# A change to a kernel

A Trainium2 kernel in raw Bass. Each change is traced through the code before it is run; then its result is given, and at the end why.

## The inputs

From the reference program:

~~~python
kernel_name = 'mk_lm_tower_d2_tok_ids512_r4_52d6c5'
~~~

The reference program's inputs, by name, type and shape:

~~~text
x: int32 [4, 1024]
mask_BS_i1_0: int32 [4, 1024]
L0_tok_tok_emb: float32 [8000, 128]
L0_tok_pos_emb: float32 [1024, 128]
L0_tok_Wq: float32 [2, 128, 128]
L0_tok_Wk: float32 [2, 128, 128]
L0_tok_Wv: float32 [2, 128, 128]
L0_tok_Wo: float32 [2, 128, 128]
L0_tok_bo: float32 [2, 128]
L0_tok_ln1_g: float32 [2, 128]
L0_tok_ln1_b: float32 [2, 128]
L0_tok_ln2_g: float32 [2, 128]
L0_tok_ln2_b: float32 [2, 128]
L0_tok_W1: float32 [2, 128, 512]
L0_tok_b1: float32 [2, 512]
L0_tok_W2: float32 [2, 512, 128]
L0_tok_b2: float32 [2, 128]
L0_attn_gamma: float32 [128]
L0_attn_beta: float32 [128]
L0_attn_w_xyz: float32 [128, 384]
L0_attn_b_xyz: float32 [384]
L0_attn_w_end: float32 [128, 128]
L0_attn_b_end: float32 [128]
L0_ffn_Wr: float32 [8, 128]
L0_ffn_W1: float32 [8, 512, 128]
L0_ffn_W2: float32 [8, 128, 512]
L1_attn_Wq: float32 [128, 128]
L1_attn_Wk: float32 [128, 64]
L1_attn_Wv: float32 [128, 64]
L1_ffn_gate_w: float32 [128, 16]
L1_ffn_gate_b: float32 [16]
L1_ffn_shared_w1: float32 [128, 192]
L1_ffn_shared_b1: float32 [192]
L1_ffn_shared_w2: float32 [96, 128]
L1_ffn_shared_b2: float32 [128]
L1_ffn_shared_act: float32 [5]
L1_ffn_expert_w1: float32 [16, 128, 192]
L1_ffn_expert_b1: float32 [16, 192]
L1_ffn_expert_w2: float32 [16, 96, 128]
L1_ffn_expert_b2: float32 [16, 128]
L1_ffn_expert_act: float32 [16, 5]
~~~

## The kernel

This version passes the check below. Parts that the changes do not touch are left out, as marked.

~~~python
from contextlib import ExitStack
import numpy as np
import concourse.bass as bass
from concourse import mybir
F32 = mybir.dt.float32
BF16 = mybir.dt.bfloat16
I32 = mybir.dt.int32
ALU = mybir.AluOpType
ACT = mybir.ActivationFunctionType
AX_X = mybir.AxisListType.X
P = 128
B, T = 4, 1024
N = B * T
CH = 512
NCH = N // CH
H, HD = 8, 16
U = B * H
VOCAB = 8000
LAYERS = 2
FF = 512
FB = FF // P
E0 = 8
E1 = 16
I1 = 96
WIN = 16
EPS = 1e-5
CREDIT = 4
SLOTS = 4
BIG = 3.0e38
OUTSIDE = -1.0e30
MASKED = -4.0e9
MASK_PARTS = (-3992977408.0, -7012352.0, -10240.0)
SCALE = 0.25
Q_PARTS = (0, 0, 1, 1, 0, 2)
K_PARTS = (0, 1, 0, 1, 2, 0)
STACK = 16 * len(Q_PARTS)
def geometry(mode):
    if mode == "window":
        qt, nt, pad = P - 2 * WIN, 12, WIN
        return dict(mode=mode, qt=qt, nt=nt, pad=pad, nq=qt * nt, nk=qt * (nt - 1) + P,
                               q_chunks=[(0, 384), (384, 384), (768, 384)],
                               k_chunks=[(0, 400), (400, 400), (800, 384)],
                               score_rows=STACK + 3, steps=3)
    return dict(mode=mode, qt=P, nt=T // P, pad=0, nq=T, nk=T,
                           q_chunks=[(0, CH), (CH, CH)], k_chunks=[(0, CH), (CH, CH)],
                           score_rows=STACK, steps=T // P)
def geometries():
    out = {}
    before = dict(calls=0, mx=0, red=0, sc=0, items=0, qk=0, chain=0)
# ... lines 50 to 65 left out
def max_steps(g):
    if g["mode"] == "window":
        return [(4 * s, 0, CH) for s in range(3)]
    out = []
    for t in range(g["nt"]):
        end = (t + 1) * P if g["mode"] == "causal" else T
        out += [(t, k0, min(CH, end - k0)) for k0 in range(0, end, CH)]
    return out
def at(n, step=1):
    return (n + CREDIT) * step
def build(nc, A):
    with ExitStack() as ctx:
        def sb(name, shape, dt=F32):
            return ctx.enter_context(nc.sbuf_tensor(name, shape, dt))
        credited = []
        def sem(name):
            return ctx.enter_context(nc.semaphore(name))
        def sems(prefix, names, dma=()):
            made = {}
            for n in list(names) + list(dma):
                made[n] = sem(f"{prefix}_{n}")
                credited.append((made[n], 16 if n in dma else 1))
            return made
        def scratch(name, shape, dt=F32):
            return nc.dram_tensor(name, shape, dt, kind="Internal").ap()
# ... lines 91 to 123 left out
        WORK = 20 * 1024 - 256
# ... lines 125 to 127 left out
            def take(shape, dt=F32, parts=P):
                n = int(np.prod(shape))
                words = n if dt in (F32, I32) else (n + 1) // 2
                v = work[0:parts, used[0]:used[0] + words]
                used[0] += words
                assert used[0] <= WORK, used[0]
                if dt != F32:
                    v = v.bitcast(dt)
                if len(shape) == 2:
                    v = v.rearrange("p (a b) -> p a b", a=shape[0])
                if len(shape) == 3:
                    v = v.rearrange("p (a b c) -> p a b c", a=shape[0], b=shape[1])
                return v
            return take
        bank = ctx.enter_context(nc.psum_tensor("bank", [P, 8, CH], F32))
# ... lines 143 to 148 left out
        s_settled = sem("settled")
        GEO = geometries()
# ... lines 151 to 153 left out
        def settled(eng):
            eng.sem_inc(s_settled, 1)
        def phase_end(eng, name, l=0):
            if name == "em":
                k = 1
            elif name in layer_phases:
                k = l * len(layer_phases) + (2 + layer_phases.index(name))
            else:
                k = 2 + LAYERS * len(layer_phases) + late_phases.index(name)
            settled(eng)
            eng.drain().then_inc(s_phase, 1)
            eng.wait_ge(s_phase, 5 * k)
            settled(eng)
        EM = sems("em", ["idx_f", "idx_T", "idx", "posed", "turned", "copied", "chain"], ["misc"])
        gathered = [sem("gathered0"), sem("gathered1")]
        take = area()
# ... lines 170 to 177 left out
        def em_sp(sp):
            sp.dma_start(em_tok, A["x"].rearrange("b (t p) -> (b t) p", p=P)).then_inc(EM["misc"], 16)
            sp.dma_start(em_pos, A["pos"].rearrange("(t p) d -> p t d", p=P)).then_inc(EM["misc"], 16)
# ... lines 181 to 193 left out
        def em_pe(pe):
            pe.wait_ge(EM["idx_f"], at(5))
            pe.transpose(bank[:, 7, 0:32], em_f, ident[0:32, 0:32]).then_inc(EM["idx_T"], 1)
            with pe.Fori(0, B) as b:
                for t in range(T // P):
                    g, n = t % 2, b * (T // P) + t
                    pe.wait_ge(EM["posed"], at(n + 1))
                    pe.wait_ge(EM["copied"], at(n + 1 - 2))
                    pe.transpose(bank[:, g, 0:P], em_sum[g], ident[:, :]).then_inc(EM["turned"], 1)
# ... lines 203 to 219 left out
        def em_act(act):
            with act.Fori(0, B) as b:
                for t in range(T // P):
                    g, n = t % 2, b * (T // P) + t
                    act.wait_ge(EM["turned"], at(n + 1))
                    act.activation(xT[:, bass.ds(n * P, P)], bank[:, g, 0:P], ACT.Copy).then_inc(EM["copied"], 1)
        LR = 4
        take = area()
# ... lines 228 to 232 left out
        LN_NAMES = ["mean", "cent", "sq", "var", "log", "rstd", "vr", "vrr", "newton", "raw", "norm", "done"]
# ... lines 234 to 246 left out
        def ln_pool(pool, S, base):
            with pool.Fori(0, NCH // LR) as i:
                for g in range(LR):
                    n = base + LR * i + g
                    t = ln_t[:, g, :]
                    pool.wait_ge(S["vr"], at(n + 1))
                    pool.tensor_tensor(t, t, ln_r[:, g, :], ALU.mult).then_inc(S["vrr"], 1)
                    pool.wait_ge(S["vrr"], at(n + 1))
                    settled(pool)
                    pool.tensor_scalar(t, t, -0.5, 1.5, ALU.mult, ALU.add).then_inc(S["newton"], 1)
        def ln_dve(v, S, base, src, gained=None):
            with v.Fori(0, NCH // LR) as i:
                for g in range(LR):
# ... lines 260 to 265 left out
                for g in range(LR):
# ... lines 267 to 269 left out
                    v.scalar_tensor_tensor(out=ln_t[:, g, :], in0=bank[:, LR + g, :], scalar=EPS,
                                           in1=ln_r[:, g, :], op0=ALU.add, op1=ALU.mult).then_inc(S["vr"], 1)
                    if gained is not None:
                        v.wait_ge(S["done"], at(gained + LR * i + g + 1 - LR))
                    v.tensor_tensor(ln_n[:, g, :], ln_c[:, g, :], ln_r[:, g, :], ALU.mult).then_inc(S["raw"], 1)
                for g in range(LR):
                    c, n = LR * i + g, base + LR * i + g
                    v.wait_ge(S["newton"], at(n + 1))
                    v.wait_ge(S["raw"], at(n + 1))
                    out = hT[:, bass.ds(c * CH, CH)] if gained is None else ln_n[:, g, :]
                    v.tensor_tensor(out, ln_n[:, g, :], ln_t[:, g, :], ALU.mult).then_inc(S["norm"], 1)
        def ln_act(act, S, base, gain):
            settled(act)
            act.preload_act_table_set("natural_log_exp_and_others")
            with act.Fori(0, NCH // LR) as i:
# ... lines 285 to 289 left out
                for g in range(LR):
# ... lines 291 to 293 left out
                    act.activation(ln_r[:, g, :], bank[:, LR + g, :], ACT.Ln,
                                   bias=eps_t[:, 0:1]).then_inc(S["log"], 1)
                for g in range(LR):
                    n = base + LR * i + g
                    act.wait_ge(S["log"], at(n + 1))
                    act.activation(ln_r[:, g, :], ln_r[:, g, :], ACT.Exp, scale=-0.5).then_inc(S["rstd"], 1)
                if gain is not None:
                    for g in range(LR):
                        act.wait_ge(S["norm"], at(base + LR * i + g + 1))
                        act.activation(hT[:, bass.ds((LR * i + g) * CH, CH)], ln_n[:, g, :], ACT.Identity,
                                       bias=gain[1], scale=gain[0]).then_inc(S["done"], 1)
        def qkv_buffers(g):
            take = area()
# ... lines 307 to 321 left out
        QB = {m: qkv_buffers(GEO[m]) for m in GEO}
        QK_NAMES = ["h", "mm", "evac", "q", "k", "chain", "m"]
        QK_DMA = ["stored", "mask", "mrows", "rope"]
        def qkv_items(g):
            items = [("q", c, w) for c, w in g["q_chunks"]] + [("k", c, w) for c, w in g["k_chunks"]]
            return items + [("v", t, 4) for t in range(0, g["nt"], 4)]
        def qkv_pool(pool, S, l, g):
            R = QB[g["mode"]]
# ... lines 330 to 343 left out
        def qkv_pe(pe, S, l, g, wq, wk, wv, wq2=None, wk2=None, bv=None):
            R = QB[g["mode"]]
# ... lines 346 to 369 left out
        def qkv_act(act, S, l, g, bq=0.0, bk=0.0):
            R = QB[g["mode"]]
# ... lines 372 to 391 left out
        def qkv_dve(v, S, l, g):
            R = QB[g["mode"]]
# ... lines 394 to 400 left out
                def link(ins):
                    ins.then_inc(S["chain"], 1)
                    count[0] += 1
                    v.wait_ge(S["chain"], at(base + count[0]))
# ... lines 405 to 433 left out
        def qkv_sp(sp, S, l, g):
            R = QB[g["mode"]]
# ... lines 436 to 440 left out
            with sp.Fori(0, B) as b:
# ... lines 442 to 447 left out
                for j, part in enumerate(Q_PARTS):
                    sp.dma_start(q_stack[bass.ds(b * H, H), j * HD:(j + 1) * HD, 0:g["nq"]],
                                 R["qp"][:, part, 0:g["nq"]]).then_inc(S["stored"], 16)
                sp.wait_ge(S["q"], at(g["before"]["qk"] + (n + 1) * (n_q + n_k)))
                for j, part in enumerate(K_PARTS):
                    sp.dma_start(k_stack[bass.ds(b * H, H), j * HD:(j + 1) * HD, 0:g["nk"]],
                                 R["kp"][:, part, 0:g["nk"]]).then_inc(S["stored"], 16)
                if g["mode"] == "window":
                    for h in range(H):
# ... lines 457 to 464 left out
        def first(g, l):
            return (g["before"]["calls"] + l) * U
# ... lines 467 to 480 left out
        AB = {m: attn_buffers(GEO[m]) for m in GEO}
        AT_NAMES = ["init", "vpad", "mx", "red", "neg", "mt", "split", "sc", "exp", "pv", "oev", "chain"]
        AT_DMA = ["load0", "load1", "load2", "load3", "row0", "row1", "row2", "row3", "z0", "z1"]
        def slot_sem(S, kind, j):
            return {"load": [S["load0"], S["load1"], S["load2"], S["load3"]], "row": [S["row0"], S["row1"], S["row2"], S["row3"]],
                    "z": [S["z0"], S["z1"]]}[kind][j]
        def scrambled(scr):
            return scr.rearrange("u d t -> u (d t)").rearrange("u (s h r) -> u s h r", s=8, h=HD)
        def attn_sp(sp, S, l, g):
            R = AB[g["mode"]]
            def load(i, j):
                u, s = 4 * i + j, slot_sem(S, "load", j)
                rows = g["score_rows"]
                sp.dma_start(R["q"][0:STACK, j, 0:g["nq"]],
                             q_stack[bass.ds(u, 1), :, 0:g["nq"]].rearrange("u r t -> (u r) t")).then_inc(s, 16)
                sp.dma_start(R["k"][0:rows, j, 0:g["nk"]],
                             k_stack[bass.ds(u, 1), 0:rows, 0:g["nk"]].rearrange("u r t -> (u r) t")).then_inc(s, 16)
                sp.dma_start(R["vc"][:, j, 0:g["nt"], :].rearrange("p t d -> p (t d)"),
                             v_flat[bass.ds(u, 1), :, 0:g["nt"] * HD].rearrange("u p x -> (u p) x")).then_inc(s, 16)
            def row(i, j):
                s = slot_sem(S, "row", j)
                sp.wait_ge(S["split"], at(first(g, l) + 4 * i + j + 1))
                for x in range(3):
                    sp.dma_start(R["q"][g["score_rows"] + x:g["score_rows"] + x + 1, j, 0:g["nq"]],
                                 R["ap"][0:g["nt"], j, x, 0:g["qt"]]).then_inc(s, 16)
            def store(i, j):
                u = 4 * i + j
                sp.wait_ge(S["oev"], at(first(g, l) + u + 1))
                for x, dst in ((0, num_scr), (32, den_scr)):
                    if g["mode"] == "causal":
                        sp.dma_start(scrambled(dst)[bass.ds(u, 1), :, :, :].rearrange("u s h r -> (u h) s r"),
                                     R["z"][x:x + HD, j % 2, 0:T].rearrange("p (s r) -> p s r", s=8)
                                     ).then_inc(slot_sem(S, "z", j % 2), 16)
                        continue
                    sp.dma_start(dst[bass.ds(u, 1), :, :].rearrange("u d t -> (u d) t"),
                                 R["z"][x:x + HD, j % 2, 0:T]).then_inc(slot_sem(S, "z", j % 2), 16)
# ... lines 517 to 534 left out
        def attn_pool(pool, S, l, g):
            R = AB[g["mode"]]
# ... lines 537 to 548 left out
        def attn_pe(pe, S, l, g):
            R = AB[g["mode"]]
            MS = max_steps(g)
            NS = len(MS) + 1
# ... lines 553 to 577 left out
            def turn_max(i, j):
                u = first(g, l) + 4 * i + j
                pe.wait_ge(S["neg"], at(u + 1))
                pe.wait_ge(S["red"], at(g["before"]["red"] + (l * U + 4 * i + j) * NS + NS - 2))
                pe.transpose(bank[0:g["nt"], (j * NS + NS - 1) % 2, 0:g["qt"]], R["m"][0:g["qt"], j, 0:g["nt"]],
                             ident[0:g["qt"], 0:g["qt"]]).then_inc(S["mt"], 1)
# ... lines 584 to 658 left out
        def attn_act(act, S, l, g):
            R = AB[g["mode"]]
# ... lines 661 to 677 left out
        def attn_dve(v, S, l, g):
            R = AB[g["mode"]]
            MS = max_steps(g)
            NS = len(MS) + 1
            def maxima(i, j):
# ... lines 683 to 695 left out
                else:
                    v.tensor_reduce(R["m"][:, j, 0:g["nt"]], R["mh"][:, j, :, :], AX_X, ALU.max).then_inc(S["neg"], 1)
                v.wait_ge(S["mt"], at(u + 1))
                mt = bank[0:g["nt"], (j * NS + NS - 1) % 2, 0:g["qt"]]
                rest = R["a"][0:g["nt"], j, 0:g["qt"]]
                part = [R["ap"][0:g["nt"], j, x, 0:g["qt"]] for x in range(3)]
                v.tensor_scalar(part[0], mt, -1.0, None, ALU.mult).then_inc(S["chain"], 1)
                v.wait_ge(S["chain"], at(3 * u + 1))
                v.scalar_tensor_tensor(out=rest, in0=mt, scalar=-1.0, in1=part[0], op0=ALU.mult,
                                       op1=ALU.subtract).then_inc(S["red"], 1)
                v.wait_ge(S["red"], at(g["before"]["red"] + (l * U + 4 * i + j) * NS + NS))
                v.tensor_copy(part[1], rest).then_inc(S["chain"], 1)
                v.wait_ge(S["chain"], at(3 * u + 2))
                v.tensor_tensor(part[2], rest, part[1], ALU.subtract).then_inc(S["chain"], 1)
                v.wait_ge(S["chain"], at(3 * u + 3))
                v.sem_inc(S["split"], 1)
# ... lines 712 to 735 left out
        take = area()
# ... lines 737 to 741 left out
        OU_NAMES = ["log", "rec", "dr", "newton", "raw", "z", "mm", "x"]
        OU_DMA = ["in0", "in1"]
        def out_sp(sp, S, l, scramble=False):
            with sp.Fori(0, B) as b:
                for g in range(2):
# ... lines 747 to 758 left out
        def out_act(act, S, l):
            settled(act)
            act.preload_act_table_set("natural_log_exp_and_others")
            with act.Fori(0, B) as b:
                for g in range(2):
                    n = l * NCH + 2 * b + g
                    act.wait_ge(S["in0"] if g == 0 else S["in1"], at(2 * (l * B + b + 1), 16))
                    act.wait_ge(S["z"], at(n + 1 - 2))
                    act.activation(ou_r[:, g, :], ou_d[:, g, :], ACT.Ln).then_inc(S["log"], 1)
                    act.wait_ge(S["log"], at(n + 1))
                    act.activation(ou_r[:, g, :], ou_r[:, g, :], ACT.Exp, scale=-1.0).then_inc(S["rec"], 1)
        def out_pool(pool, S, l):
            with pool.Fori(0, B) as b:
                for g in range(2):
                    n = l * NCH + 2 * b + g
                    pool.wait_ge(S["rec"], at(n + 1))
                    pool.wait_ge(S["z"], at(n + 1 - 2))
                    pool.tensor_tensor(ou_t[:, g, :], ou_d[:, g, :], ou_r[:, g, :], ALU.mult).then_inc(S["dr"], 1)
                    pool.wait_ge(S["dr"], at(n + 1))
                    settled(pool)
                    pool.tensor_scalar(ou_t[:, g, :], ou_t[:, g, :], -1.0, 2.0, ALU.mult, ALU.add
                                       ).then_inc(S["newton"], 1)
        def out_dve(v, S, l, bias, project=True):
            def z(n, g):
                v.wait_ge(S["rec"], at(n + 1))
                v.wait_ge(S["mm"], at(n + 1 - 2))
                v.tensor_tensor(ou_z[:, g, :], ou_n[:, g, :], ou_r[:, g, :], ALU.mult).then_inc(S["raw"], 1)
                v.wait_ge(S["raw"], at(n + 1))
                v.wait_ge(S["newton"], at(n + 1))
                v.tensor_tensor(ou_z[:, g, :], ou_z[:, g, :], ou_t[:, g, :], ALU.mult).then_inc(S["z"], 1)
            def add(n, g, c):
                x = xT[:, bass.ds(c * CH, CH)]
                if project:
                    v.wait_ge(S["mm"], at(n + 1))
                    v.scalar_tensor_tensor(out=x, in0=bank[:, g, :], scalar=bias, in1=x, op0=ALU.add,
                                           op1=ALU.add).then_inc(S["x"], 1)
                else:
                    v.wait_ge(S["z"], at(n + 1))
                    v.tensor_tensor(x, x, ou_z[:, g, :], ALU.add).then_inc(S["mm"], 1)
            with v.Fori(0, B) as b:
                n = l * NCH + 2 * b
# ... lines 800 to 803 left out
        def out_pe(pe, S, l, wo):
            with pe.Fori(0, B) as b:
                for g in range(2):
                    n = l * NCH + 2 * b + g
                    pe.wait_ge(S["z"], at(n + 1))
                    pe.wait_ge(S["x"], at(n + 1 - 2))
                    pe.matmul(bank[:, g, :], wo, ou_z[:, g, :], start=True, stop=True).then_inc(S["mm"], 1)
        take = area()
        ff_r = take([2, FB, CH])
        FF_NAMES = ["up", "act", "down", "x"]
        def ffn_pe(pe, S, l):
            def up(c, g):
                for k in range(FB):
                    pe.wait_ge(S["act"], at((l * NCH + c) * FB + k + 1 - 4))
                    pe.matmul(bank[:, k, :], w_tok1[:, k * P:(k + 1) * P], hT[:, bass.ds(c * CH, CH)],
                              start=True, stop=True).then_inc(S["up"], 1)
            def down(c, g):
                pe.wait_ge(S["x"], at(l * NCH + c + 1 - 2))
                for k in range(FB):
                    pe.wait_ge(S["act"], at((l * NCH + c) * FB + k + 1))
                    last = pe.matmul(bank[:, 4 + g, :], w_tok2[:, k, :], ff_r[:, g, k, :],
                                     start=(k == 0), stop=(k == FB - 1))
                last.then_inc(S["down"], 1)
# ... lines 827 to 835 left out
        def ffn_act(act, S, l):
            with act.Fori(0, NCH // 2) as i:
                for g in range(2):
                    c = l * NCH + 2 * i + g
                    act.wait_ge(S["down"], at(c + 1 - 2))
                    for k in range(FB):
                        act.wait_ge(S["up"], at(c * FB + k + 1))
                        act.activation(ff_r[:, g, k, :], bank[:, k, :], ACT.Relu,
                                       bias=b1_tok[:, k:k + 1]).then_inc(S["act"], 1)
        def ffn_dve(v, S, l):
            with v.Fori(0, NCH // 2) as i:
                for g in range(2):
                    v.wait_ge(S["down"], at(l * NCH + 2 * i + g + 1))
                    x = xT[:, bass.ds((2 * i + g) * CH, CH)]
                    v.scalar_tensor_tensor(out=x, in0=bank[:, 4 + g, :], scalar=vec_tok[:, 5:6], in1=x,
                                           op0=ALU.add, op1=ALU.add).then_inc(S["x"], 1)
        NT_ = N // P
        take = area()
# ... lines 854 to 857 left out
        GA_NAMES = ["mm", "lg", "turn", "tok", "chain", "shift", "exp", "gates", "rows", "copied"]
        GA_DMA = ["out"]
        def gate_views(E):
            return [x[:, 0:NT_ * E].rearrange("p (t e) -> p t e", e=E) for x in ga_buf]
        def gate_pe(pe, S, E, wr):
# ... lines 863 to 876 left out
            for x in range(NT_ * E // P):
                last = pe.transpose(bank[:, 4, x * P:(x + 1) * P], ga_buf[5][:, x * P:(x + 1) * P], ident[:, :])
            last.then_inc(S["rows"], 1)
        def gate_act(act, S, E, bias):
            with act.Fori(0, NCH // 2) as i:
                for g in range(2):
                    n = 2 * i + g
                    act.wait_ge(S["mm"], at(n + 1))
                    act.wait_ge(S["turn"], at(n + 1 - 2))
                    act.activation(ga_l[0:E, g, :], bank[0:E, g, :], ACT.Identity, bias=bias).then_inc(S["lg"], 1)
            key = gate_views(E)[1]
            act.wait_ge(S["shift"], at(1))
            act.activation(key, key, ACT.Exp).then_inc(S["exp"], 1)
        def gate_dve(v, S, E):
            lt, key, order, first, second, w = gate_views(E)
            count = [0]
            def link(ins):
                ins.then_inc(S["chain"], 1)
                count[0] += 1
                v.wait_ge(S["chain"], at(count[0]))
            def wide(x):
                return x.unsqueeze(2).broadcast_to([P, NT_, E])
            def pick(one, source, top):
                link(v.tensor_reduce(top, source, AX_X, ALU.max))
                link(v.tensor_tensor(key, source, wide(top), ALU.is_equal))
                link(v.tensor_tensor(key, key, order, ALU.mult))
                link(v.tensor_reduce(ga_m[2], key, AX_X, ALU.max))
                link(v.tensor_tensor(one, order, wide(ga_m[2]), ALU.is_equal))
# ... lines 905 to 924 left out
            link(v.reciprocal(ga_m[3], ga_m[2]))
            v.tensor_tensor(w, key, wide(ga_m[3]), ALU.mult).then_inc(S["gates"], 1)
            v.wait_ge(S["rows"], at(1))
            n = NT_ * E // P
            v.tensor_copy(ga_out[:, 0:n, :], bank[:, 4, 0:n * P].rearrange("p (a b) -> p a b", a=n)
                          ).then_inc(S["copied"], 1)
        def gate_sp(sp, S, E, scr):
            sp.wait_ge(S["copied"], at(1))
            sp.dma_start(scr.rearrange("t e p -> (t e) p").rearrange("(x r) p -> r x p", r=P),
                         ga_out[:, 0:NT_ * E // P, :]).then_inc(S["out"], 16)
            sp.wait_ge(S["out"], at(1, 16))
        take = area()
# ... lines 937 to 939 left out
        MO_NAMES = ["up", "act", "down", "t", "x"]
        MO_DMA = ["g0", "g1", "g2", "g3"]
        def moe_sp(sp, S):
            with sp.Fori(0, NCH) as c:
                for e in range(E0):
                    sp.wait_ge(S["t"], at(c * E0 + e + 1 - 4))
                    sp.dma_start(mo_g[:, e % 4, :].rearrange("p (t q) -> p t q", t=4),
                                 g0_scr[bass.ds(c * 4, 4), e, :].partition_broadcast(P)
                                 ).then_inc([S["g0"], S["g1"], S["g2"], S["g3"]][e % 4], 16)
        def moe_pe(pe, S):
            def up(c, e):
                for k in range(FB):
                    pe.wait_ge(S["act"], at((c * E0 + e) * FB + k + 1 - 4))
                    pe.matmul(bank[:, k, :], w_e1[:, e, k * P:(k + 1) * P], hT[:, bass.ds(c * CH, CH)],
                              start=True, stop=True).then_inc(S["up"], 1)
            def down(c, e):
                n = c * E0 + e
                pe.wait_ge(S["t"], at(n + 1 - 2))
                for k in range(FB):
                    pe.wait_ge(S["act"], at(n * FB + k + 1))
                    last = pe.matmul(bank[:, 4 + e % 2, :], w_e2[:, e, k, :], mo_r[:, e % 2, k, :],
                                     start=(k == 0), stop=(k == FB - 1))
                last.then_inc(S["down"], 1)
# ... lines 963 to 974 left out
        def moe_act(act, S):
            settled(act)
            act.preload_act_table(ACT.Gelu)
            with act.Fori(0, NCH) as c:
                for e in range(E0):
                    n = c * E0 + e
                    act.wait_ge(S["down"], at(n + 1 - 2))
                    for k in range(FB):
                        act.wait_ge(S["up"], at(n * FB + k + 1))
                        act.activation(mo_r[:, e % 2, k, :], bank[:, k, :], ACT.Gelu).then_inc(S["act"], 1)
        def moe_dve(v, S):
            with v.Fori(0, NCH) as c:
                for e in range(E0):
                    n = c * E0 + e
                    v.wait_ge(S["down"], at(n + 1))
                    v.wait_ge([S["g0"], S["g1"], S["g2"], S["g3"]][e % 4], at(c * 2 + e // 4 + 1, 16))
                    v.wait_ge(S["x"], at(n + 1 - 2))
                    v.tensor_tensor(mo_t[:, e % 2, :], bank[:, 4 + e % 2, :], mo_g[:, e % 4, :],
                                    ALU.mult).then_inc(S["t"], 1)
                    v.wait_ge(S["t"], at(n + 1))
                    x = xT[:, bass.ds(c * CH, CH)]
                    v.tensor_tensor(x, x, mo_t[:, e % 2, :], ALU.add).then_inc(S["x"], 1)
        E2 = E1 + 1
        ROWS = E2 * I1
        KB = -(-ROWS // P)
        GB = E1 * I1 // P
        take = area()
        sw_wg = take([ROWS])
        sw_wu = take([ROWS])
        sw_w2 = take([KB, P])
        sw_p = take([7, KB])
        sw_c = take([2, KB])
        sw_n = take([2, KB])
        sw_eb = take([P])
        sw_cw = take([CH])
        sw_g = take([4, CH])
        sw_gt = take([3, CH])
        sw_gg = take([4, CH])
        sw_sg = take([3, CH])
        sw_ut = take([3, CH])
        sw_u = take([4, CH])
        sw_t = take([2, CH])
        sw_o = take([3, CH])
        SW_NAMES = ["prep", "ones", "hg", "hu", "gt", "ut", "gg", "clip", "u", "sg", "t", "o", "down", "x"]
        SW_DMA = ["w", "g0", "g1", "g2", "g3", "cw"]
        def rows(k):
            return min(P, ROWS - k * P)
        def over(c, k, r):
            if k >= r:
                return at(c * KB + k + 1 - r)
            last = max(x for x in range(KB) if x % r == k)
            return at(c * KB + last + 1 - KB)
        def segments(k):
            out, r = [], k * P
            while r < (k + 1) * P:
                end = min((k + 1) * P, (r // I1 + 1) * I1)
                out.append((r - k * P, end - r, r // I1))
                r = end
            return out
        def swi_sp(sp, S):
            for dst, src in ((sw_wg, A["sw1g"]), (sw_wu, A["sw1u"]), (sw_w2, A["sw2"]), (sw_p, A["sact"]),
                             (sw_eb[0:E2], A["sb2"])):
                sp.dma_start(dst, src).then_inc(S["w"], 16)
            sp.wait_ge(S["ones"], at(1))
            with sp.Fori(0, NCH) as c:
                sp.wait_ge(S["down"], at(c * KB))
                sp.dma_start(sw_cw[0:E1, :].rearrange("e (t q) -> e t q", t=4),
                             g1_scr[bass.ds(c * 4, 4), :, :].rearrange("t e q -> e t q")).then_inc(S["cw"], 16)
                for k in range(GB):
                    sp.wait_ge(S["u"], at(c * KB + k + 1 - 4 if k >= 4 else c * KB + GB - 4 + k + 1 - KB))
                    for r, n, e in segments(k):
                        sp.dma_start(sw_g[r:r + n, k % 4, :].rearrange("p (t q) -> p t q", t=4),
                                     g1_scr[bass.ds(c * 4, 4), e, :].partition_broadcast(n)
                                     ).then_inc([S["g0"], S["g1"], S["g2"], S["g3"]][k % 4], 16)
        def swi_pool(pool, S):
            pool.memset(sw_cw[0:E2, :], 1.0).then_inc(S["ones"], 1)
            pool.wait_ge(S["prep"], at(5))
            with pool.Fori(0, NCH) as c:
                for k in range(KB):
                    n, m = c * KB + k, rows(k)
                    pool.wait_ge(S["gt"], at(n + 1))
                    pool.wait_ge(S["t"], over(c, k, 4))
                    settled(pool)
                    pool.tensor_scalar(sw_gg[0:m, k % 4, :], sw_gt[0:m, k % 3, :], sw_n[0:m, 0, k:k + 1],
                                       None, ALU.max).then_inc(S["gg"], 1)
                    pool.wait_ge(S["ut"], at(n + 1))
                    pool.wait_ge(S["o"], over(c, k, 4))
                    settled(pool)
                    pool.tensor_scalar(sw_u[0:m, k % 4, :], sw_ut[0:m, k % 3, :], sw_n[0:m, 1, k:k + 1],
                                       sw_p[0:m, 4, k:k + 1], ALU.max, ALU.add).then_inc(S["clip"], 1)
                    pool.wait_ge(S["clip"], at(n + 1))
                    if k < GB:
                        pool.wait_ge([S["g0"], S["g1"], S["g2"], S["g3"]][k % 4],
                                     at(2 * (c * (GB // 4) + k // 4 + 1), 16))
                        pool.tensor_tensor(sw_u[0:m, k % 4, :], sw_u[0:m, k % 4, :], sw_g[0:m, k % 4, :],
                                           ALU.mult).then_inc(S["u"], 1)
                    else:
                        pool.sem_inc(S["u"], 1)
        def swi_pe(pe, S):
            def hidden(c, k):
                m = rows(k)
                for x, (w, done, read) in enumerate(((sw_wg, S["hg"], S["gt"]), (sw_wu, S["hu"], S["ut"]))):
                    pe.wait_ge(read, over(c, k, 3))
                    pe.matmul(bank[0:m, 3 * x + k % 3, :], w[:, k * P:k * P + m],
                              hT[:, bass.ds(c * CH, CH)], start=True, stop=True).then_inc(done, 1)
            def down(c, k):
                if k == 0:
                    pe.wait_ge(S["x"], at(c))
                    pe.wait_ge(S["cw"], at(c + 1, 16))
                    pe.matmul(bank[:, 6, :], sw_eb[0:E2, :], sw_cw[0:E2, :], start=True, stop=False)
                pe.wait_ge(S["o"], at(c * KB + k + 1))
                pe.matmul(bank[:, 6, :], sw_w2[0:rows(k), k, :], sw_o[0:rows(k), k % 3, :],
                          start=False, stop=(k == KB - 1)).then_inc(S["down"], 1)
            def chunk(c, more):
                for k in range(KB):
                    if k + 3 < KB:
                        hidden(c, k + 3)
                    elif more:
                        hidden(c + 1, k + 3 - KB)
                    down(c, k)
            pe.wait_ge(S["w"], at(5, 16))
            for k in range(3):
                hidden(0, k)
            with pe.Fori(0, NCH - 1) as c:
                chunk(c, True)
            chunk(NCH - 1, False)
        def swi_act(act, S):
            act.wait_ge(S["prep"], at(1))
            act.activation(sw_c, sw_c, ACT.Exp, scale=-1.0).then_inc(S["prep"], 1)
            act.wait_ge(S["prep"], at(2))
            act.activation(sw_c, sw_c, ACT.Ln, bias=one_t[:, 0:1]).then_inc(S["prep"], 1)
            settled(act)
            act.preload_act_table(ACT.Sigmoid)
            with act.Fori(0, NCH) as c:
                for k in range(KB):
                    m = rows(k)
                    act.wait_ge(S["gg"], at(c * KB + k + 1))
                    act.wait_ge(S["t"], over(c, k, 3))
                    act.activation(sw_sg[0:m, k % 3, :], sw_gg[0:m, k % 4, :], ACT.Sigmoid,
                                   scale=sw_p[0:m, 2, k:k + 1]).then_inc(S["sg"], 1)
        def swi_dve(v, S):
            raw = sw_p[:, 5:7, :]
            v.wait_ge(S["w"], at(5, 16))
            v.scalar_tensor_tensor(out=sw_c, in0=raw, scalar=-1.0, in1=raw, op0=ALU.mult,
                                   op1=ALU.max).then_inc(S["prep"], 1)
            v.wait_ge(S["prep"], at(3))
            v.scalar_tensor_tensor(out=sw_c, in0=raw, scalar=0.0, in1=sw_c, op0=ALU.max,
                                   op1=ALU.add).then_inc(S["prep"], 1)
            v.wait_ge(S["prep"], at(4))
            v.tensor_scalar(sw_n, sw_c, -1.0, None, ALU.mult).then_inc(S["prep"], 1)
            def clip_above(c, k):
                n, m = c * KB + k, rows(k)
                for x, (ready, done, read, dst) in enumerate(((S["hg"], S["gt"], S["gg"], sw_gt),
                                                              (S["hu"], S["ut"], S["clip"], sw_ut))):
                    v.wait_ge(ready, at(n + 1))
                    v.wait_ge(read, over(c, k, 3))
                    v.tensor_scalar(dst[0:m, k % 3, :], bank[0:m, 3 * x + k % 3, :], sw_p[0:m, x, k:k + 1],
                                    sw_c[0:m, x, k:k + 1], ALU.add, ALU.min).then_inc(done, 1)
            def product(c, k):
                n, m = c * KB + k, rows(k)
                v.wait_ge(S["sg"], at(n + 1))
                v.scalar_tensor_tensor(out=sw_t[0:m, k % 2, :], in0=sw_sg[0:m, k % 3, :],
                                       scalar=sw_p[0:m, 3, k:k + 1], in1=sw_gg[0:m, k % 4, :],
                                       op0=ALU.mult, op1=ALU.mult).then_inc(S["t"], 1)
                v.wait_ge(S["t"], at(n + 1))
                v.wait_ge(S["u"], at(n + 1))
                v.wait_ge(S["down"], over(c, k, 3))
                v.tensor_tensor(sw_o[0:m, k % 3, :], sw_t[0:m, k % 2, :], sw_u[0:m, k % 4, :],
                                ALU.mult).then_inc(S["o"], 1)
            def chunk(c, more):
                for k in range(KB):
                    if k + 2 < KB:
                        clip_above(c, k + 2)
                    elif more:
                        clip_above(c + 1, k + 2 - KB)
                    product(c, k)
                v.wait_ge(S["down"], at((c + 1) * KB))
                x = xT[:, bass.ds(c * CH, CH)]
                v.tensor_tensor(x, x, bank[:, 6, :], ALU.add).then_inc(S["x"], 1)
            clip_above(0, 0)
            clip_above(0, 1)
            with v.Fori(0, NCH - 1) as c:
                chunk(c, True)
            chunk(NCH - 1, False)
        take = area()
        fi_s = take([2, CH])
        fi_o = take([2, CH])
        FI = sems("fi", ["staged", "turned", "copied"], ["out0", "out1"])
        def fin_dve(v):
            with v.Fori(0, NCH // 2) as i:
                for g in range(2):
                    v.wait_ge(FI["turned"], at(2 * i + g + 1 - 2))
                    v.tensor_copy(fi_s[:, g, :], xT[:, bass.ds((2 * i + g) * CH, CH)]).then_inc(FI["staged"], 1)
        def fin_pe(pe):
            with pe.Fori(0, NCH // 2) as i:
                for g in range(2):
                    pe.wait_ge(FI["staged"], at(2 * i + g + 1))
                    pe.wait_ge(FI["copied"], at(2 * i + g + 1 - 2))
                    for t in range(4):
                        last = pe.transpose(bank[:, g, t * P:(t + 1) * P], fi_s[:, g, t * P:(t + 1) * P], ident[:, :])
                    last.then_inc(FI["turned"], 1)
        def fin_act(act):
            with act.Fori(0, NCH // 2) as i:
                for g in range(2):
                    act.wait_ge(FI["turned"], at(2 * i + g + 1))
                    act.wait_ge(FI["out0"] if g == 0 else FI["out1"], at(i, 16))
                    act.activation(fi_o[:, g, :], bank[:, g, :], ACT.Copy).then_inc(FI["copied"], 1)
        def fin_sp(sp):
            with sp.Fori(0, NCH // 2) as i:
                for g in range(2):
                    sp.wait_ge(FI["copied"], at(2 * i + g + 1))
                    sp.dma_start(A["out"][bass.ds((2 * i + g) * CH, CH), :].rearrange("(t q) d -> q t d", q=P),
                                 fi_o[:, g, :].rearrange("p (t d) -> p t d", t=4)
                                 ).then_inc(FI["out0"] if g == 0 else FI["out1"], 16)
            sp.wait_ge(FI["out0"], at(NCH // 2, 16))
            sp.wait_ge(FI["out1"], at(NCH // 2, 16))
        win, full, causal = (GEO[m] for m in ("window", "full", "causal"))
        LN = sems("ln", LN_NAMES)
        QKV = sems("qkv", QK_NAMES, QK_DMA)
        AT = sems("attn", AT_NAMES, AT_DMA)
        OT, O0, O1 = (sems(x, OU_NAMES, OU_DMA) for x in ("out_tok", "out_a0", "out_a1"))
        FT = sems("ffn_tok", FF_NAMES)
        G0, G1 = (sems(x, GA_NAMES, GA_DMA) for x in ("gate0", "gate1"))
        MO = sems("moe", MO_NAMES, MO_DMA)
        SW = sems("swi", SW_NAMES, SW_DMA)
        RE = sems("res", ["x"])
        v_flat = v_scr.rearrange("b h p x -> (b h) p x")
        N_W = 11
        ln_at = lambda k: NCH * k
        def vt(i):
            return vec_tok[:, i:i + 1]
        def va(i):
            return vec_a0[:, i:i + 1]
        def started(eng):
            eng.wait_ge(s_credit, 1)
            eng.wait_ge(s_const, 2)
        block = ctx.enter_context(nc.Block())
        @block.sync
        def _(sp):
            started(sp)
            em_sp(sp)
            for dst, src in ((w_a0, A["a0_w"]), (vec_a0, A["a0_v"]), (bv_a0, A["a0_bv"]), (w_a1, A["a1_w"]),
                             (wr0, A["wr0"]), (wr1, A["wr1"]), (br1, A["br1"]), (w_e1, A["e1"]), (w_e2, A["e2"])):
                sp.dma_start(dst[:], src).then_inc(s_w, 16)
            phase_end(sp, "em")
            with sp.Fori(0, LAYERS) as l:
                for dst, src in ((w_tok, A["tok_w"]), (w_tok1, A["tok_w1"]), (w_tok2, A["tok_w2"]),
                                 (vec_tok, A["tok_v"]), (b1_tok, A["tok_b1"])):
                    shape = "o p a b -> (o p) a b" if len(dst.shape) == 3 else "o p a -> (o p) a"
                    s = src[bass.ds(l, 1)]
                    sp.dma_start(dst[:], s.rearrange(shape)).then_inc(s_wl, 16)
                phase_end(sp, "ln1", l)
                qkv_sp(sp, QKV, l, win)
# ... lines 1228 to 1262 left out
        def _(pool):
# ... lines 1264 to 1276 left out
            pool.wait_ge(s_const, 1)
            def keep(m, pattern, base, mult):
                return pool.affine_select(out=m, in_=m, compare_op=ALU.is_ge, fill=OUTSIDE, base=base,
                                          pattern=pattern, channel_multiplier=mult)
            qt = P - 2 * WIN
            order = [0]
            def link(ins):
                ins.then_inc(s_pool, 1)
                order[0] += 1
                pool.wait_ge(s_pool, order[0])
# ... lines 1287 to 1393 left out
        def _(v):
# ... lines 1395 to 1413 left out
            with v.Fori(0, NCH) as c:
                x = xT[:, bass.ds(c * CH, CH)]
                v.tensor_tensor(x, x, hT[:, bass.ds(c * CH, CH)], ALU.add).then_inc(RE["x"], 1)
            v.wait_ge(RE["x"], at(NCH))
            phase_end(v, "res")
# ... lines 1419 to 1499 left out
def rope_tables():
    t = np.arange(T, dtype=np.float64)
    out = []
    for d in (P, P // 2):
        i = np.arange(d // 2, dtype=np.float64)
        theta = 10000.0 ** (-(2.0 * (i - 1.0))) / d
        ang = t[:, None] * theta[None, :]
        cos, sin = np.cos(ang).astype(np.float32), np.sin(ang).astype(np.float32)
        c = np.repeat(cos, 2, axis=1).T
        s = np.stack([sin, -sin], axis=-1).reshape(T, d).T
        out.append((c, s))
    return out
def kernel(**inputs):
# ... lines 1513 to 1516 left out
    def pack(*arrays):
        return np.ascontiguousarray(np.stack(arrays, axis=-1))
    def blocks(rows):
        short = -len(rows) % P
        rows = np.concatenate([rows, np.zeros((short, rows.shape[1]), rows.dtype)])
        return rows.reshape(-1, P, rows.shape[1]).transpose(1, 0, 2)
    def columns(w, order):
        return w[:, order]
# ... lines 1525 to 1560 left out
    for name, v in arrays.items():
        v = np.ascontiguousarray(v)
        sent[f"in_{name}"] = v
        aps[name] = nc.dram_tensor(f"in_{name}", v.shape, _mybir.dt.from_np(v.dtype), kind="ExternalInput").ap()
    aps["out"] = nc.dram_tensor("out", (N, P), _mybir.dt.float32, kind="ExternalOutput").ap()
# ... lines 1566 to 1569 left out
~~~

## The check

Each version is built for the chip and then run in the instruction-level simulator with its race detector on. The run must end, and the outputs must be finite and agree with the reference within bounds. A version can fail by a data race, a semaphore race, a deadlock, NaN or inf, wrong values, a read of memory that it has not written, or a refusal by the build. The simulator fills memory that was never written with NaN and refuses most reads of bytes that still belong to an earlier tile. The race detector takes semaphore waits and drains, with what follows from them, as order. Queue order serves between TensorE's matmuls and transposes, except in the row-tile case below; on another engine it does not order a compute instruction's write after an earlier compute instruction's read, whatever the distance. It also counts as data races, when nothing orders them, two engines on one PSUM bank and 32-partition quadrant, reads included; two matmuls from different row tiles of one tiling mode into one bank and quadrant; and two Pool instructions in which different Q7 cores both read or both write the same 16 partitions, the cores being counted from each operand's start partition. A wait on an engine's compute instruction covers its earlier compute instructions. Most reads of SBUF or PSUM bytes last written under another tensor's name are refused, padding included.

## Change 1, to the kernel above

~~~diff
--- before.py
+++ after.py
@@ -1048,28 +1048,14 @@
                                      ).then_inc([S["g0"], S["g1"], S["g2"], S["g3"]][k % 4], 16)
         def swi_pool(pool, S):
             pool.memset(sw_cw[0:E2, :], 1.0).then_inc(S["ones"], 1)
-            pool.wait_ge(S["prep"], at(5))
             with pool.Fori(0, NCH) as c:
-                for k in range(KB):
-                    n, m = c * KB + k, rows(k)
-                    pool.wait_ge(S["gt"], at(n + 1))
-                    pool.wait_ge(S["t"], over(c, k, 4))
-                    settled(pool)
-                    pool.tensor_scalar(sw_gg[0:m, k % 4, :], sw_gt[0:m, k % 3, :], sw_n[0:m, 0, k:k + 1],
-                                       None, ALU.max).then_inc(S["gg"], 1)
-                    pool.wait_ge(S["ut"], at(n + 1))
-                    pool.wait_ge(S["o"], over(c, k, 4))
-                    settled(pool)
-                    pool.tensor_scalar(sw_u[0:m, k % 4, :], sw_ut[0:m, k % 3, :], sw_n[0:m, 1, k:k + 1],
-                                       sw_p[0:m, 4, k:k + 1], ALU.max, ALU.add).then_inc(S["clip"], 1)
-                    pool.wait_ge(S["clip"], at(n + 1))
-                    if k < GB:
-                        pool.wait_ge([S["g0"], S["g1"], S["g2"], S["g3"]][k % 4],
-                                     at(2 * (c * (GB // 4) + k // 4 + 1), 16))
-                        pool.tensor_tensor(sw_u[0:m, k % 4, :], sw_u[0:m, k % 4, :], sw_g[0:m, k % 4, :],
-                                           ALU.mult).then_inc(S["u"], 1)
-                    else:
-                        pool.sem_inc(S["u"], 1)
+                for k in range(GB):
+                    pool.wait_ge(S["clip"], at(c * KB + k + 1))
+                    pool.wait_ge([S["g0"], S["g1"], S["g2"], S["g3"]][k % 4],
+                                 at(2 * (c * (GB // 4) + k // 4 + 1), 16))
+                    pool.tensor_tensor(sw_u[:, k % 4, :], sw_u[:, k % 4, :], sw_g[:, k % 4, :],
+                                       ALU.mult).then_inc(S["u"], 1)
+                pool.sem_inc(S["u"], 1)
         def swi_pe(pe, S):
             def hidden(c, k):
                 m = rows(k)
@@ -1103,15 +1089,32 @@
             act.activation(sw_c, sw_c, ACT.Exp, scale=-1.0).then_inc(S["prep"], 1)
             act.wait_ge(S["prep"], at(2))
             act.activation(sw_c, sw_c, ACT.Ln, bias=one_t[:, 0:1]).then_inc(S["prep"], 1)
-            settled(act)
             act.preload_act_table(ACT.Sigmoid)
-            with act.Fori(0, NCH) as c:
+            def move(c, k):
+                for x, (ready, done, read, dst) in enumerate(((S["hg"], S["gt"], S["gg"], sw_gt),
+                                                              (S["hu"], S["ut"], S["clip"], sw_ut))):
+                    m = rows(k)
+                    act.wait_ge(ready, at(c * KB + k + 1))
+                    act.wait_ge(read, over(c, k, 3))
+                    act.activation(dst[0:m, k % 3, :], bank[0:m, 3 * x + k % 3, :], ACT.Identity,
+                                   bias=sw_p[0:m, x, k:k + 1]).then_inc(done, 1)
+            def chunk(c, more):
                 for k in range(KB):
+                    if k + 2 < KB:
+                        move(c, k + 2)
+                    elif more:
+                        move(c + 1, k + 2 - KB)
                     m = rows(k)
                     act.wait_ge(S["gg"], at(c * KB + k + 1))
                     act.wait_ge(S["t"], over(c, k, 3))
                     act.activation(sw_sg[0:m, k % 3, :], sw_gg[0:m, k % 4, :], ACT.Sigmoid,
                                    scale=sw_p[0:m, 2, k:k + 1]).then_inc(S["sg"], 1)
+            act.wait_ge(S["prep"], at(8))
+            move(0, 0)
+            move(0, 1)
+            with act.Fori(0, NCH - 1) as c:
+                chunk(c, True)
+            chunk(NCH - 1, False)
         def swi_dve(v, S):
             raw = sw_p[:, 5:7, :]
             v.wait_ge(S["w"], at(5, 16))
@@ -1122,14 +1125,20 @@
                                    op1=ALU.add).then_inc(S["prep"], 1)
             v.wait_ge(S["prep"], at(4))
             v.tensor_scalar(sw_n, sw_c, -1.0, None, ALU.mult).then_inc(S["prep"], 1)
-            def clip_above(c, k):
+            for x, part in enumerate((sw_n[:, 1, :], sw_c[:, 1, :], sw_p[:, 1, :])):
+                v.wait_ge(S["prep"], at(5 + x))
+                v.tensor_tensor(part, part, sw_p[:, 4, :], ALU.add).then_inc(S["prep"], 1)
+            v.wait_ge(S["prep"], at(8))
+            def clip(c, k):
                 n, m = c * KB + k, rows(k)
-                for x, (ready, done, read, dst) in enumerate(((S["hg"], S["gt"], S["gg"], sw_gt),
-                                                              (S["hu"], S["ut"], S["clip"], sw_ut))):
-                    v.wait_ge(ready, at(n + 1))
-                    v.wait_ge(read, over(c, k, 3))
-                    v.tensor_scalar(dst[0:m, k % 3, :], bank[0:m, 3 * x + k % 3, :], sw_p[0:m, x, k:k + 1],
-                                    sw_c[0:m, x, k:k + 1], ALU.add, ALU.min).then_inc(done, 1)
+                v.wait_ge(S["gt"], at(n + 1))
+                v.wait_ge(S["t"], over(c, k, 4))
+                v.tensor_scalar(sw_gg[0:m, k % 4, :], sw_gt[0:m, k % 3, :], sw_c[0:m, 0, k:k + 1],
+                                sw_n[0:m, 0, k:k + 1], ALU.min, ALU.max).then_inc(S["gg"], 1)
+                v.wait_ge(S["ut"], at(n + 1))
+                v.wait_ge(S["o"], over(c, k, 4))
+                v.tensor_scalar(sw_u[0:m, k % 4, :], sw_ut[0:m, k % 3, :], sw_c[0:m, 1, k:k + 1],
+                                sw_n[0:m, 1, k:k + 1], ALU.min, ALU.max).then_inc(S["clip"], 1)
             def product(c, k):
                 n, m = c * KB + k, rows(k)
                 v.wait_ge(S["sg"], at(n + 1))
@@ -1144,15 +1153,15 @@
             def chunk(c, more):
                 for k in range(KB):
                     if k + 2 < KB:
-                        clip_above(c, k + 2)
+                        clip(c, k + 2)
                     elif more:
-                        clip_above(c + 1, k + 2 - KB)
+                        clip(c + 1, k + 2 - KB)
                     product(c, k)
                 v.wait_ge(S["down"], at((c + 1) * KB))
                 x = xT[:, bass.ds(c * CH, CH)]
                 v.tensor_tensor(x, x, bank[:, 6, :], ALU.add).then_inc(S["x"], 1)
-            clip_above(0, 0)
-            clip_above(0, 1)
+            clip(0, 0)
+            clip(0, 1)
             with v.Fori(0, NCH - 1) as c:
                 chunk(c, True)
             chunk(NCH - 1, False)
~~~

### Trace

1. The diff, in order.
   - `swi_pool`: drops the `prep` wait and both `tensor_scalar`s with their `gt`, `t`, `ut`, `o` waits. It keeps the gate multiply on `sw_u[:, k % 4]` for `range(GB)`, plus one `sem_inc(S["u"], 1)` per chunk.
   - `swi_act`: drops `settled(act)`. It adds `move` (banks 0-5 to `sw_gt`/`sw_ut`, increments `gt`/`ut`), a `prep` wait at 8, and a chunk loop that moves two blocks ahead.
   - `swi_dve` prologue: three in-place adds of `sw_p[:, 4, :]` into `sw_n`, `sw_c`, `sw_p` row 1, with `prep` going 6, 7, 8.
   - `swi_dve`: `clip_above` becomes `clip`, which writes `sw_gg` and `sw_u` (4 slots) and increments `gg` and `clip`.
   - `swi_dve` chunk: calls `clip(c, k + 2)` or `clip(c + 1, k + 2 - KB)` before `product(c, k)`.

2. Constants. ROWS = 17 * 96 = 1632, KB = 13, GB = 12, rows(12) = 96, so `sw_u[:, ...]` for k < 12 covers full 128-row blocks. No buffer grows.

3. `prep` count. DVE makes 1, ACT 2 and 3, DVE 4 and 5, then the loop waits 5, 6, 7 and makes 6, 7, 8. Each increment follows a wait for the previous count. `sw_n` is computed from `sw_c` at count 5, before `sw_c` row 1 is shifted at 7, so `sw_n` row 1 is -c + p4. ACT reads `sw_p` row 1 as bias after `at(8)`. Closed.

4. Values. Before: max(min(hu + b, c), -c) + p4. After: max(min(hu + b + p4, c + p4), -c + p4). These are equal up to rounding. The gate half has the same min and max with unshifted `sw_c` and `sw_n` row 0. `tensor_scalar` gets two fp32 pointer scalars, which the Trainium skill's Vector engine page allows when they share a dtype.

5. ACT operands. `ACT.Identity` reads PSUM and writes SBUF with a [P,1] bias, the form `gate_act` also uses. ScalarE may read PSUM. Does the Sigmoid table cover Identity? Per the Trainium skill on ScalarE activation tables, cheap functions including identity appear in every set. The dropped `settled(act)` had no pending wait in front of it, since the Ln activation took the `at(2)` wait. No failure is shown there.

6. Banks. PE `hidden` waits `gt`/`ut` at `over(c, k, 3)`, now incremented by ACT's reads of the same banks. For k = 3 that is at(c*13 + 1), the move of block 0 from bank 0 or 3. DVE no longer reads banks 0-5. Bank 6 stays with PE and DVE under `down`/`x`. Closed.

7. `move` slots. `move(c, k)` waits `gg`/`clip` at `over(c, k, 3)`. For k = 12: at(c*13 + 10), clip of block 9. For `move(1, 0)`: last = 12, giving at(1*13 + 12 + 1 - 13) = at(13), the clip of block 12, which DVE issues at its trip k = 10. ACT runs this at its trip k = 11. It can be met.

8. `u` count. Pool gives 12 multiplies and one `sem_inc`, 13 per chunk. Formerly `pool.wait_ge(S["clip"], at(n + 1))` stood before the `sem_inc` and, on Pool's own instruction, covered the k = 11 multiply. Now `sem_inc` follows that multiply with nothing between. Can it overtake? The Trainium skill's PSUM page says a sequencer increment can fire while an engine instruction is still in flight. So `v.wait_ge(S["u"], at(12))` in `product(0, 11)` can be met by `sem_inc` before multiply 11 ends. This is a possible semaphore race, open, and its first obvious victim is `product(0, 11)`.

9. DVE `clip` waits: are they satisfiable from DVE's own queue? The waits are `v.wait_ge(S["t"], over(c, k, 4))` and `v.wait_ge(S["o"], over(c, k, 4))`. Both `t` and `o` are incremented only by `product`, on this same engine.
   - Prologue: clip(0,0) needs t at(0 + 12 + 1 - 13) = at(0). clip(0,1) needs at(9 + 1 - 13) = at(-3). Both are met by credit.
   - Trip k = 0: clip(0,2) needs at(-2). Trip 1: clip(0,3) needs at(11 + 1 - 13) = at(-1). Met.
   - Trip 2: clip(0,4) needs at(1), product 0 done. Met.
   - Trip 6: clip(0,8) needs at(5), products 0-4; 0-5 are issued. Met.
   - Trip 10: clip(0,12) needs at(9), products 0-8; 0-9 are issued. Met.
   - Trip 11: 13 < 13 is false, so `clip(1, 0)`. Here k = 0 < 4, last = max(x with x % 4 == 0, x < 13) = 12, and the value is at(13 + 12 + 1 - 13) = at(13).

10. At trip 11, before `product(0, 11)`, DVE has issued products 0 to 10, so `t` is at(11), or 15 with the credit. The wait asks for at(13), or 17. The missing increments come from `product(0, 11)` and `product(0, 12)`, which lie after this wait in DVE's own stream. No other engine increments `t`. Does another path raise it? ACT increments `sg`, Pool `u`, PE `down`; none touches `t`. DVE stops for ever.

11. Was this present before? Thirteen blocks in four slots put block 12 and next block 0 both in slot 0, a reuse distance of 1, while DVE clips two blocks ahead. The wait is a true slot dependency: sw_gg slot 0 is still needed by product 12.

12. Consequence for the others. PE stands at `down(0, 11)` awaiting `o`; SP's chunk 1 stands at `S["down"]`, at(13); ACT stands at `move(1, 2)` awaiting `hg`. Nothing releases DVE.

13. Ranking. The self-wait in step 10 is certain on every schedule, in chunk 0. The step 8 increment is a second fault; its clear victims, product(0, 11) and the SP refill of chunk 1, lie after the stop, though a strict detector could flag it sooner. The forecast is a hang.

Verdict before the run: it deadlocks (chance of passing: 2 in 100).

### Result

The version failed with a semaphore race.

~~~text
SemaphoreRace: DVE (I-11025) waits for semaphore $240 swi_u >= 14, which can be met by Pool (I-2707) (incremented it to 14) and also by Pool (I-2718) (incremented it to 17): on hardware the wait may pass after either.
~~~

## Trying a fix

Step 8 found this: Pool's 17 is the bare `sem_inc`, unordered after the increment to 14, multiply k = 9, which DVE's `product(0, 9)` awaits. Pool needs a wait on multiply 11. Step 10's deadlock remains behind it; a fifth `sw_gg` and `sw_u` slot cures that.

~~~diff
--- before.py
+++ after.py
@@ -1010,8 +1010,8 @@
         sw_g = take([4, CH])
         sw_gt = take([3, CH])
-        sw_gg = take([4, CH])
+        sw_gg = take([5, CH])
         sw_sg = take([3, CH])
         sw_ut = take([3, CH])
-        sw_u = take([4, CH])
+        sw_u = take([5, CH])
         sw_t = take([2, CH])
         sw_o = take([3, CH])
@@ -1054,6 +1054,7 @@
                     pool.wait_ge([S["g0"], S["g1"], S["g2"], S["g3"]][k % 4],
                                  at(2 * (c * (GB // 4) + k // 4 + 1), 16))
-                    pool.tensor_tensor(sw_u[:, k % 4, :], sw_u[:, k % 4, :], sw_g[:, k % 4, :],
+                    pool.tensor_tensor(sw_u[:, k % 5, :], sw_u[:, k % 5, :], sw_g[:, k % 4, :],
                                        ALU.mult).then_inc(S["u"], 1)
+                pool.wait_ge(S["u"], at(c * KB + GB))
                 pool.sem_inc(S["u"], 1)
         def swi_pe(pe, S):
@@ -1108,5 +1109,5 @@
                     act.wait_ge(S["gg"], at(c * KB + k + 1))
                     act.wait_ge(S["t"], over(c, k, 3))
-                    act.activation(sw_sg[0:m, k % 3, :], sw_gg[0:m, k % 4, :], ACT.Sigmoid,
+                    act.activation(sw_sg[0:m, k % 3, :], sw_gg[0:m, k % 5, :], ACT.Sigmoid,
                                    scale=sw_p[0:m, 2, k:k + 1]).then_inc(S["sg"], 1)
             act.wait_ge(S["prep"], at(8))
@@ -1133,10 +1134,10 @@
                 n, m = c * KB + k, rows(k)
                 v.wait_ge(S["gt"], at(n + 1))
-                v.wait_ge(S["t"], over(c, k, 4))
-                v.tensor_scalar(sw_gg[0:m, k % 4, :], sw_gt[0:m, k % 3, :], sw_c[0:m, 0, k:k + 1],
+                v.wait_ge(S["t"], over(c, k, 5))
+                v.tensor_scalar(sw_gg[0:m, k % 5, :], sw_gt[0:m, k % 3, :], sw_c[0:m, 0, k:k + 1],
                                 sw_n[0:m, 0, k:k + 1], ALU.min, ALU.max).then_inc(S["gg"], 1)
                 v.wait_ge(S["ut"], at(n + 1))
-                v.wait_ge(S["o"], over(c, k, 4))
-                v.tensor_scalar(sw_u[0:m, k % 4, :], sw_ut[0:m, k % 3, :], sw_c[0:m, 1, k:k + 1],
+                v.wait_ge(S["o"], over(c, k, 5))
+                v.tensor_scalar(sw_u[0:m, k % 5, :], sw_ut[0:m, k % 3, :], sw_c[0:m, 1, k:k + 1],
                                 sw_n[0:m, 1, k:k + 1], ALU.min, ALU.max).then_inc(S["clip"], 1)
             def product(c, k):
@@ -1144,10 +1145,10 @@
                 v.wait_ge(S["sg"], at(n + 1))
                 v.scalar_tensor_tensor(out=sw_t[0:m, k % 2, :], in0=sw_sg[0:m, k % 3, :],
-                                       scalar=sw_p[0:m, 3, k:k + 1], in1=sw_gg[0:m, k % 4, :],
+                                       scalar=sw_p[0:m, 3, k:k + 1], in1=sw_gg[0:m, k % 5, :],
                                        op0=ALU.mult, op1=ALU.mult).then_inc(S["t"], 1)
                 v.wait_ge(S["t"], at(n + 1))
                 v.wait_ge(S["u"], at(n + 1))
                 v.wait_ge(S["down"], over(c, k, 3))
-                v.tensor_tensor(sw_o[0:m, k % 3, :], sw_t[0:m, k % 2, :], sw_u[0:m, k % 4, :],
+                v.tensor_tensor(sw_o[0:m, k % 3, :], sw_t[0:m, k % 2, :], sw_u[0:m, k % 5, :],
                                 ALU.mult).then_inc(S["o"], 1)
             def chunk(c, more):
~~~

The bare increment now follows all twelve multiplies. With five slots, `clip(1, 0)` asks for at(11) with products 0 to 10 issued, and `clip(1, 1)` for at(12) with one more, so DVE's own queue can meet both. The area grows by 1024 words, from 19023 to 20047, under 20224. `sw_g` keeps four slots. The remaining risk is a further ordering fault between ACT and DVE at the chunk boundary; the printed waits show none. Chance of passing: 87 in 100.

The patched version passed the check.

The pass confirms that the patched version meets the check; it was not run on a chip. The added wait cures the race: the `sem_inc` now follows multiply 11. It holds back no multiply: the next chunk's first one waits for `g0`, which SP refills only after `down` at(13), and that already follows multiply 11. The change keeps its division of work. The deadlock rests on the code's arithmetic, since no run showed it, and neither repair was tested alone.

## Why change 1 failed

The rule comes from the Trainium skill's PSUM page: a bare sequencer increment, with no wait or drain that covers them, is no completion signal for engine instructions dispatched before it. The exposure starts early because DVE issues `clip(0, 11)` before `product(0, 9)`.

The passing kernel had `pool.wait_ge(S["clip"], at(n + 1))` before the `sem_inc`, on a Pool instruction issued after multiply 11. On a chip DVE could read `sw_u` before its gate multiply lands.

The trace in hindsight. Step 8 found the right increment but named `product(0, 11)` as its first obvious victim. It left out the look-ahead: `clip(c, k + 2)` runs before `product(c, k)`, so at k = 9 Pool already has the `clip` counts for multiplies 9 to 11.

Step 13 repeated the error in ranking: it weighed only victims after the stop. The exposed wait belongs to k = 9, and the self-wait comes only at k = 11. Step 13 also differs from the code on the SP refill of chunk 1, which it calls a victim: the refill first waits `down` at(13), which needs `product(0, 12)` and so all 13 increments of `u`, multiply 11 included.

The arithmetic of steps 9 and 10 holds: `clip(1, 0)` needs `t` at `at(13)` with only 11 products issued. By the code that is a real second fault, though no run shows it. The patched version does not have it: block 12 sits in slot 2 of five, and `over(1, 0, 5)` gives `at(11)`.

To carry over. When a change leaves a bare `sem_inc` behind engine instructions that raise the same semaphore, find every wait on it for which the `sem_inc` is ordered neither after the wait nor after the increments that the wait counts, and include in that search what a look-ahead lets run early. Rank that against a later hang by the loop trip at which each is met.
